# A change to a kernel

A Trainium2 kernel in raw Bass. Each change is traced through the code before it is run; then its result is given, and at the end why.

## The inputs

From the reference program:

~~~python
kernel_name = 'mk_sandwich_d1_jaxref_r4_061a62'
~~~

The reference program's inputs, by name, type and shape:

~~~text
L0_attn_hidden_states: float32 [2, 1024, 512]
L0_attn_w_qkv: float32 [512, 1536]
L0_attn_b_qkv: float32 [1536]
L0_attn_w_proj: float32 [512, 512]
L0_attn_b_proj: float32 [512]
L0_ffn_gate_w: float32 [8, 512]
L0_ffn_w1: float32 [8, 352, 512]
L0_ffn_w2: float32 [8, 512, 352]
L0_ffn_w3: float32 [8, 352, 512]
L0_ffn_sw1: float32 [352, 512]
L0_ffn_sw2: float32 [512, 352]
L0_ffn_sw3: float32 [352, 512]
L0_ffn_expert_bias: float32 [8]
~~~

## The kernel

This version passes the check below. Parts that the changes do not touch are left out, as marked.

~~~python
import math
from contextlib import ExitStack
import numpy as np
import concourse.bass as bass
from concourse import mybir
F32 = mybir.dt.float32
F32R = mybir.dt.float32r
BF16 = mybir.dt.bfloat16
U32 = mybir.dt.uint32
I32 = mybir.dt.int32
ALU = mybir.AluOpType
ACT = mybir.ActivationFunctionType
AXIS = mybir.AxisListType
P = 128
B, S, D = 2, 1024, 512
HEADS, HD = 16, 32
GROUPS = HEADS // 4
STEPS = B * GROUPS
DC = D // P
CH = 512
HALVES = S // CH
CHUNKS = B * HALVES
TT = CH // P
QT = S // P
HID = 352
MT = 3
MROWS = [128, 128, HID - 256]
E = 8
EPS = 1e-5
MASKED = -1e30
QMID = 256
def slopes():
    start = 2.0 ** (-2.0 ** (-(math.log2(HEADS) - 3)))
    return np.array([start * start ** i for i in range(HEADS)], np.float32)
def listed():
    e, n = np.arange(E), np.arange(8)
    return np.concatenate([e, TS + REGION * e, np.tile(TS * n, E),
                           (n[None, :] <= e[:, None]).reshape(-1), np.arange(TILES),
                           E ** np.arange(PACKED)]).astype(np.float32)
# ... lines 40 to 42 left out
    rel = np.where(c <= p, HD * (c - p), MASKED).astype(np.float32)
# ... lines 44 to 56 left out
    def __init__(self, sem, per_turn):
        self.sem, self.per_turn, self.n, self.base = sem, per_turn, 0, 0
    def turn(self, index):
        assert self.n in (0, self.per_turn), self.n
        self.base, self.n = index * self.per_turn, 0
    def start(self, base):
        self.base, self.n = base, 0
    def post(self, ins):
        ins.then_inc(self.sem, 1)
        self.n += 1
    @property
    def count(self):
        return self.base + self.n
    def link(self, eng, ins):
        self.post(ins)
        eng.wait_ge(self.sem, self.count)
SCORE_UNITS = [(pair, qc, j) for pair in range(2) for qc in range(2) for j in range(4 * qc + 4)]
MAX_UNITS = [(h, i) for h in range(4) for k in range(QT // 2) for i in (QT - 1 - k, QT // 2 - 1 - k)]
NS, NM = len(SCORE_UNITS), len(MAX_UNITS)
BATCHES = NS // 2
EARLY = 5
SHIFT_AHEAD = 3
MAX_PER_BATCH = [1, 2, 3, 3, 3, 3, 3, 3, 3, 3, 3, 2]
def spread_maxima():
    at = [[] for _ in range(STEPS * BATCHES)]
    for it in range(1, STEPS):
        end = it * BATCHES - SHIFT_AHEAD
        first, u, counts = end - BATCHES, 0, MAX_PER_BATCH
        if it == 1:
            n, u = end, EARLY
            first, counts = 0, [(NM - u + n - 1 - k) // n for k in range(n)]
        for g, count in zip(range(first, end), counts):
            at[g] += [(it, k) for k in range(u, u + count)]
            u += count
        assert u == NM
    return at
MAX_FROM = 12 - NM // DC
def max_in_a(g, d):
    n = (g - MAX_FROM) * DC + d
    return [n] if n >= 0 else []
def max_bank(u):
    return 2 * (u % 2)
def score_bank(v, e):
    return 3 + 2 * (v % 2) + e
VALUE_BANK = 7
INVERT_AT = 5
SHIFT_BANK, SHIFT_COLS = 2, slice(3 * P, 4 * P)
SHIFT_CLEAR = 1
MAX_AT = spread_maxima()
SHIFT_AT = {it * BATCHES - SHIFT_AHEAD: it for it in range(1, STEPS)}
PROJ_AT = [3, 4, 5, 6]
ROOTS_AT = [17, 22]
def group_of(v):
    pair, qc, _ = SCORE_UNITS[v]
    return 2 * pair + qc
GROUP_LAST = [max(v for v in range(NS) if group_of(v) == g) for g in range(4)]
GROUP_END = {v: g for g, v in enumerate(GROUP_LAST)}
TS = 256
TILES = (2 * B * S + E * (TS - 1)) // TS
REGION = TS + B * S
ROWS = E * REGION + TS
PACKED = 8
WORDS = -(-TILES // PACKED)
LISTED = 8 + E + 64 + 64 + TILES + PACKED
PLAN = [("proj", 1, 0), ("tr", 0, 0), ("tr", 0, 1), ("hilo", 0), ("proj", 1, 1), ("gate", 0),
# ... lines 122 to 135 left out
SEATED = [u for u in PLAN if u[0] in ("tr", "proj", "gate", "logits", "hid", "rank", "count")]
ROOTS = [(0, 0), (0, 1)] + [u[1:] for u in PLAN if u[0] == "root"]
SEATS = 4
RING = 4
G_PARTS = ((slice(0, P), slice(0, MT - 1)), (slice(0, MROWS[-1]), slice(MT - 1, MT)))
def slot(u):
    return SEATED.index(u) % SEATS
def bank(u):
    return 2 * slot(u)
def used(u):
    return SEATED.index(u) + 1
def freed(u):
    return SEATED.index(u) // SEATS + 1
def root_of(c, n):
    return ROOTS.index((c, n)) + 1
def tail_bank(c, t):
    return 4 * (c % 2) + t
A_CHAIN = 3
NORM_AT = 3
def build(nc, x_in, wqkv, bqk, bv, wp, bp, gate, fold, w1, w3, w2, sw1, sw3, sw2, eb,
          rel, pos, slp_in, ident_in, future_in, lists_in, upper_in, out):
    ctx = ExitStack()
    with ctx:
        def sem(name):
            return ctx.enter_context(nc.semaphore(name))
        def place(stack, name, shape, dt):
            return stack.enter_context(nc.sbuf_tensor(name, shape, dt))
        qk_d = nc.dram_tensor("qk_split", (STEPS, 2, 2, P, S), F32, kind="Internal").ap()
        v_d = nc.dram_tensor("v_rows", (CHUNKS, CH, D), F32, kind="Internal").ap()
        att_d = nc.dram_tensor("attended", (CHUNKS, GROUPS, P, CH), F32, kind="Internal").ap()
        x1_d = nc.dram_tensor("after_attention", (CHUNKS, P, TT, D), F32, kind="Internal").ap()
        xs_d = nc.dram_tensor("rows_by_expert", (ROWS, D), BF16, kind="Internal").ap()
        ro_d = nc.dram_tensor("results_by_tile", (TILES * TS, D), BF16, kind="Internal").ap()
        g_d = nc.dram_tensor("shared_hidden", (CHUNKS - 1, 2, P, MT, CH), F32, kind="Internal").ap()
        rec_d = nc.dram_tensor("one_over_sums", (STEPS, 4, S), F32, kind="Internal").ap()
        w13r = place(ctx, "w13r", [P, E, 2, DC, HID], BF16)
        w2r = place(ctx, "w2r", [P, E, MT, D], BF16)
        ident = place(ctx, "ident", [P, P], F32)
        identb = place(ctx, "identb", [P, P], BF16)
# ... lines 175 to 182 left out
        shift = place(ctx, "shift", [P, 4, QT], F32)
# ... lines 184 to 306 left out
        lower_e = lists[:, 80:144].rearrange("p (e f) -> p e f", f=8)
        eights = lists[:, 144 + TILES:144 + TILES + PACKED].rearrange("p (w j) -> p w j", w=1)
        number_s = lists[:, 144:144 + TILES].rearrange("p (s o) -> p s o", o=1)
        ps = ctx.enter_context(nc.psum_tensor("ps", [P, 8, 512], F32))
        wraw_third = [wraw[:, 0, :, :], wraw[:, 1, :, :], wraw_v[:, :, :]]
        ident_loaded = sem("ident_loaded")
        biases_in = sem("biases_in")
# ... lines 314 to 320 left out
        wraw_in = [sem(f"wraw_in{n}") for n in range(3)]
# ... lines 322 to 327 left out
        a_xn = sem("a_xn")
        a_tr = sem("a_tr")
        a_xhi = sem("a_xhi")
        a_xlo = sem("a_xlo")
        a_mm = sem("a_mm")
        a_hi = sem("a_hi")
        a_ev = sem("a_ev")
        qk_stored = [sem(f"qk_stored{n}") for n in range(4)]
        v_stored = [sem(f"v_stored{n}") for n in range(4)]
        b_tab = sem("b_tab")
        b_init = sem("b_init")
        b_rows_init = sem("b_rows_init")
        b_in = [[sem(f"b_in{n}{pair}") for pair in range(2)] for n in range(2)]
        b_vin = [sem(f"b_vin{n}") for n in range(2)]
        b_alibi = sem("b_alibi")
        b_kbias = sem("b_kbias")
        b_s1 = sem("b_s1")
        b_max = sem("b_max")
        b_shift = sem("b_shift")
        b_shT = sem("b_shT")
# ... lines 348 to 416 left out
        def wait_alone(eng, sem, value):
            eng.wait_ge(sem, value)
            eng.sem_inc(waited_alone, 1)
        @block.sync
        def _(sp):
            sp.dma_start(ident[:, :], ident_in).then_inc(ident_loaded, 16)
            wq = wqkv.rearrange("(d p) n -> p d n", p=P)
            x_chunks = x_in.rearrange("b (h t p) n -> (b h) p t n", h=HALVES, p=P)
            qk_chunks = qk_d.rearrange("(b g) t l p (h n) -> b h g t p l n", b=B, h=HALVES)
            def store_a(c, last):
                if not last:
                    wait_alone(sp, a_xn, c + 1)
                    sp.dma_start(x_a[:, :, :], x_chunks[c + 1]).then_inc(ax_in, 16)
                for g in range(12):
                    slot = g % 4
                    sp.wait_ge(a_ev, c * 12 + g + 1)
                    if g < 8:
                        sp.dma_start(qk_chunks[c // HALVES, c % HALVES, g % 4, g // 4],
                                     qk_out[:, slot, :, :].bitcast(F32)).then_inc(qk_stored[slot], 16)
                    else:
                        sp.dma_start(v_d[c, slot * P:(slot + 1) * P, :], v_out[:, slot, :]
                                     ).then_inc(v_stored[slot], 16)
            sp.dma_start(x_a[:, :, :], x_chunks[0]).then_inc(ax_in, 16)
            for third in range(3):
                sp.dma_start(wraw_third[third], wq[:, :, third * D:(third + 1) * D]
                             ).then_inc(wraw_in[third], 16)
            sp.dma_start(pos_b[:, :], pos).then_inc(b_tab, 16)
            sp.dma_start(slp[:, :, :], slp_in.rearrange("g p h -> p g h")).then_inc(b_tab, 16)
            sp.dma_start(bqk_a[:, :], bqk).then_inc(biases_in, 16)
            sp.dma_start(bv_a[:, :], bv).then_inc(biases_in, 16)
            v_steps = v_d.rearrange("(b c) (j p) (g d) -> b g p (c j) d", b=B, p=P, d=P)
            def load_values(it, pair):
                cols = slice(64 * pair, 64 * (pair + 1))
                sp.dma_start(v_st[it % 2][:, :, cols], v_steps[it // GROUPS, it % GROUPS, :, :, cols]
                             ).then_inc(b_vin[it % 2], 16)
            def load_pair(it, pair):
                if it >= 2:
                    sp.wait_ge(b_exp, 2 * ((it - 2) * NS + (pair + 1) * NS // 2))
                heads = slice(2 * pair, 2 * pair + 2)
                for t, dst, halves in ((0, q_st[it % 2], (0, 1, 0)), (1, k_st[it % 2], (0, 0, 1))):
                    for r, l in enumerate(halves):
                        sp.dma_start(dst[HD * r:HD * (r + 1), heads, :].bitcast(F32),
                                     qk_d[it, t, l, 64 * pair:64 * (pair + 1), :]
                                     .rearrange("(h d) n -> d h n", d=HD)).then_inc(b_in[it % 2][pair], 16)
                if it >= 2:
                    sp.wait_ge(b_pv, (it - 2) * NS + (pair + 1) * NS // 2)
                if it:
                    load_values(it, pair)
            def store_rows(it):
                rows = q_st[it % 2][:, :, :].bitcast(F32)
                sp.wait_ge(b_shhi, it + 1)
                sp.dma_start(rows[96:97, :, :].rearrange("p h (i n) -> p (h i) n", n=P),
                             shift_hi[:, :].bitcast(F32)).then_inc(b_rows, 16)
                sp.wait_ge(b_shlo, it + 1)
                sp.dma_start(rows[97:98, :, :].rearrange("p h (i n) -> p (h i) n", n=P),
                             shift_lo[:, :].bitcast(F32)).then_inc(b_rows, 16)
            def store_pair(it, pair):
                sp.wait_ge(b_raw, 4 * it + 2 * pair + 2)
                if pair == 0 and it:
                    sp.wait_ge(b_rec, it)
                for e in range(2):
                    row = 64 * pair + HD * e
                    sp.dma_start(sums[row:row + HD, :],
                                 raw[64 + HD * e:65 + HD * e, pair, :, :]
                                 .rearrange("p c (m n) -> p (c m) n", n=HD)).then_inc(sums_in[pair], 16)
                sp.dma_start(att_by_step(it)[64 * pair:64 * (pair + 1)], raw[0:64, pair, :, :]
                             ).then_inc(att_stored[pair], 16)
            def store_recips(it):
                sp.wait_ge(b_rec, it + 1)
                sp.dma_start(rec_d[it].rearrange("h (m n) -> (h m) n", n=HD), recips[:, :]
                             ).then_inc(recs_out, 16)
            def att_by_step(it):
                return att_d.rearrange("(b c) g p n -> b g p c n", c=HALVES)[it // GROUPS, it % GROUPS]
            with sp.Fori(0, CHUNKS - 1) as c:
                store_a(c, False)
            sp.wait_ge(w_lo_done, 3)
            sp.wait_ge(a_xn, CHUNKS)
            sp.wait_ge(a_tr, CHUNKS * DC)
            for s in range(4):
                sp.wait_ge(qk_stored[s], 16 * 2 * HALVES)
                sp.wait_ge(v_stored[s], 16 * HALVES)
            sp.dma_start(rel_b[:, :], rel).then_inc(b_tab, 16)
            load_pair(0, 0)
            load_pair(0, 1)
            store_a(CHUNKS - 1, True)
            store_rows(0)
            sp.wait_ge(a_mm, 12 * CHUNKS)
            load_values(0, 0)
            load_pair(1, 0)
            load_values(0, 1)
            load_pair(1, 1)
            load_pair(2, 0)
            store_pair(0, 0)
            store_rows(1)
            for s in range(4):
                sp.wait_ge(qk_stored[s], 16 * 2 * CHUNKS)
                sp.wait_ge(v_stored[s], 16 * CHUNKS)
            for it in range(1, STEPS - 2):
                load_pair(it + 1, 1)
                store_pair(it - 1, 1)
# ... lines 517 to 525 left out
            def load_rec(c, r):
                for h in range(4):
                    sp.dma_start(rec_c[HD * h:HD * (h + 1), :, :],
                                 rec_chunks[c // HALVES, c % HALVES, 2 * r:2 * r + 2, h, :]
                                 .partition_broadcast(HD)
                                 ).then_inc(c_rec, 16)
            def load_att(c):
                sp.dma_start(att_c[:, :, :], att_d[c].rearrange("g p n -> p g n")).then_inc(c_att, 16)
# ... lines 534 to 554 left out
            def heads_in(n):
                sp.wait_ge(c_proj, n)
                load_att(n)
                sp.wait_ge(c_mul, GROUPS * n)
                load_rec(n, 0)
            def recips_in(n):
                sp.wait_ge(c_mul, GROUPS * n + 2)
                load_rec(n, 1)
# ... lines 563 to 572 left out
            def residual_out(n):
                sp.wait_ge(c_x1, n + 1)
                sp.dma_start(x1_d[n], x_c[:, :, :]).then_inc(x1_stored, 16)
            def residual_in(n):
                sp.wait_ge(c_xn, n)
                sp.wait_ge(x1_stored, 16 * n)
                sp.dma_start(x_c[:, :, :], x_chunks[n]).then_inc(c_x, 16)
            def store_g(c):
                sp.wait_ge(c_glo, MT * (c + 1))
                for k, g in ((0, g_hi), (1, g_lo)):
                    for rows, tiles in G_PARTS:
                        sp.dma_start(g_d[c, k, rows, tiles, :], g[rows, tiles, :].bitcast(F32)
                                     ).then_inc(g_out, 16)
# ... lines 586 to 606 left out
            def tile_in(s):
                row = sp.value_load(tab_r[0:1, s:s + 1], min_val=0, max_val=ROWS - TS)
                if s >= 3:
                    sp.wait_ge(e_first, MT * (s - 2))
                sp.dma_start_transpose(xsT[:, s % 3, :, :], xs_d[bass.ds(row, TS), :]
                                       ).then_inc(xs_in[s % 3], 16)
            def load_g(c):
                for k, g in ((0, gin_hi[c]), (1, gin_lo[c])):
                    for rows, tiles in G_PARTS:
                        sp.dma_start(g[rows, tiles, :].bitcast(F32), g_d[c, k, rows, tiles, :]
                                     ).then_inc(g_in[c], 16)
            def load_x1(c):
                sp.dma_start(x1_t[c % 2][:, :, :], x1_d[c]).then_inc(f_x1[c % 2], 16)
            def store_y(c, h):
                sp.wait_ge(f_out[h], c + 1)
                sp.dma_start(out_chunks[c, :, 2 * h:2 * h + 2, :],
                             y_t[c % 2][:, 2 * h:2 * h + 2, :]).then_inc(y_stored[c % 2], 16)
# ... lines 624 to 645 left out
        def _(pool):
            pool.dma_start(future[:, :], future_in).then_inc(mask_in, 16)
            pool.dma_start(upper[:, :], upper_in).then_inc(upper_in_place, 16)
            pool.memset(ones_b[:, :], 1.0).then_inc(ones_set, 1)
            pool.memset(empty[:, :, :], 0.0).then_inc(ones_set, 1)
            pool.wait_ge(wraw_in[2], 16)
            for e in range(E):
                pool.dma_start(w13r[:, e, 0, :, :], w1[e].rearrange("(d p) n -> p d n", p=P)
                               ).then_inc(routed_in, 16)
                pool.dma_start(w13r[:, e, 1, :, :], w3[e].rearrange("(d p) n -> p d n", p=P)
                               ).then_inc(routed_in, 16)
                pool.dma_start(w2r[:, e, :, :], w2[e].rearrange("m p n -> p m n")
                               ).then_inc(routed_in, 16)
            pool.wait_ge(ones_set, 2)
            for e in range(E + 1):
                pool.dma_start(xs_d[REGION * e:REGION * e + TS, :].rearrange("(h p) n -> p h n", p=P),
                               empty[:, :, :].to_broadcast([P, TS // P, D])).then_inc(pads_in, 16)
            pool.wait_ge(b_tab, 48)
            pool.wait_ge(a_xn, CHUNKS)
            def alibi_table(it, h):
                if it or h >= 2:
                    wait_alone(pool, b_max, (it * 4 + h - 1) * QT)
                pool.tensor_scalar(alibi[h % 2][:, :], rel_b[:, :], slp[:, it % GROUPS, h:h + 1], None,
                                   ALU.mult).then_inc(b_alibi, 1)
            def tables(it):
                for h in range(2):
                    alibi_table(it, h)
                if it >= 2:
                    wait_alone(pool, b_exp, 2 * NS * (it - 1))
                for h in range(4):
                    last = pool.tensor_scalar(key_bias[it % 2][:, h, :], pos_b[:, 0:8],
                                              slp[:, it % GROUPS, h:h + 1], None, ALU.mult)
                last.then_inc(b_kbias, 1)
                for h in range(2, 4):
                    alibi_table(it, h)
            tables(0)
            pool.wait_ge(b_kbias, 1)
            pool.wait_ge(b_alibi, 4)
            pool.memset(k_st[0][96:98, :, :].bitcast(F32), 1.0).then_inc(b_rows_init, 1)
            pool.wait_ge(a_mm, 12 * CHUNKS)
            pool.wait_ge(b_rows_init, 1)
            pool.memset(ones[:, :], 1.0).then_inc(b_init, 1)
            tables(1)
            pool.wait_ge(b_kbias, 2)
            pool.wait_ge(b_alibi, 8)
            pool.memset(k_st[1][96:98, :, :].bitcast(F32), 1.0).then_inc(b_rows_init, 1)
            pool.wait_ge(b_rows_init, 2)
            for it in range(2, STEPS):
                tables(it)
            def normalise_heads(c):
                for g in range(GROUPS):
                    if g == 0:
                        wait_alone(pool, c_att, 16 * (c + 1))
                    if g % 2 == 0:
                        wait_alone(pool, c_rec, 16 * 4 * (2 * c + g // 2 + 1))
                    pool.tensor_tensor(att_c[:, g, :], att_c[:, g, :], rec_c[:, g % 2, :], ALU.mult
                                       ).then_inc(c_mul, 1)
# ... lines 703 to 745 left out
            def split_w(third):
                act.wait_ge(wraw_in[third], 16)
                act.copy(wqkv_hi[:, :, third * D:(third + 1) * D], wraw_third[third]
                         ).then_inc(w_hi_done, 1)
            def root_a(c):
                act.wait_ge(a_var, c + 1)
                act.activation(std_a[:, :], var_a[:, :], ACT.Sqrt).then_inc(a_std, 1)
            def high_a(c):
                for d in range(DC):
                    act.wait_ge(a_tr, c * DC + d + 1)
                    if d == 0 and not (isinstance(c, int) and c == 0):
                        act.wait_ge(a_mm, c * 12)
                    act.copy(xT_hi_a[:, d, :], ps[:, d, :]).then_inc(a_xhi, 1)
# ... lines 759 to 795 left out
            def shift_rows(it):
                act.wait_ge(b_shT, it + 1)
                if it:
                    act.wait_ge(b_rows, 32 * it)
                act.copy(shift_hi[:, :], ps[0:4 * QT, SHIFT_BANK, SHIFT_COLS]).then_inc(b_shhi, 1)
            def root(n):
                act.wait_ge(c_var, n)
                act.activation(std_c[:, :], var_c[:, :], ACT.Sqrt).then_inc(c_std, 1)
            def copy_out(it, g):
                act.wait_ge(b_pv, it * NS + GROUP_LAST[g] + 1)
                if g % 2 == 0 and it:
                    act.wait_ge(att_stored[g // 2], 16 * it)
                    act.wait_ge(sums_in[g // 2], 32 * it)
                act.copy(raw[:, g // 2, g % 2, :], ps[:, VALUE_BANK, :]).then_inc(b_raw, 1)
# ... lines 810 to 869 left out
            def expert_store(s):
                act.wait_ge(e_act, s + 1)
                act.wait_ge(e_dve, s + 1)
                act.dma_start(ro_d[TS * s:TS * (s + 1), :].rearrange("(h p) n -> p h n", p=P),
                              ro[:, s % 2, :, :]).then_inc(ro_out[s % 2], 16)
            def expert_out(s):
                act.wait_ge(e_down, 2 * s + 1)
                if s >= 2:
                    act.wait_ge(ro_out[s % 2], 16 * (s // 2))
                act.copy(ro[:, s % 2, 0, :], ps[:, 2 * s % 4, :]).then_inc(e_act, 1)
# ... lines 880 to 927 left out
        def _(dve):
            ca = Chain(a_chain, A_CHAIN)
            cc = Chain(c_chain, None)
            def norm_a(c):
                ca.turn(c)
                wait_alone(dve, ax_in, 16 * (c + 1))
                for t in range(TT):
                    last = dve.bn_stats(st_a[:, t, :], x_a[:, t, :])
                ca.post(last)
                wait_alone(dve, a_chain, ca.count)
                for t in range(TT):
                    last = dve.bn_aggr(mv_a[:, t, :], st_a[:, t, :])
                ca.link(dve, last)
                dve.tensor_scalar(var_a[:, :], mv_a[:, :, 1], EPS, None, ALU.add).then_inc(a_var, 1)
                dve.wait_ge(a_std, c + 1)
                ca.link(dve, dve.reciprocal(rstd_a[:, :], std_a[:, :]))
                for t in range(TT):
                    last = dve.tensor_scalar(xn_a[:, t, :], x_a[:, t, :], mv_a[:, t, 0:1],
                                             rstd_a[:, t:t + 1], ALU.subtract, ALU.mult)
                last.then_inc(a_xn, 1)
            def low_a(c):
                for d in range(DC):
                    dve.wait_ge(a_xhi, c * DC + d + 1)
                    dve.tensor_tensor(xT_lo_a[:, d, :], ps[:, d, :], xT_hi_a[:, d, :],
                                      ALU.subtract).then_inc(a_xlo, 1)
            def split_w(third):
                dve.wait_ge(w_hi_done, third + 1)
                dve.tensor_tensor(wqkv_lo[:, :, third * D:(third + 1) * D], wraw_third[third],
                                  wqkv_hi[:, :, third * D:(third + 1) * D], ALU.subtract
                                  ).then_inc(w_lo_done, 1)
            def row_max(it, u):
                h, i = MAX_UNITS[u]
                width = P * (i + 1)
                if u % QT == 0:
                    dve.wait_ge(b_alibi, it * 4 + h + 1)
                if u == 0 and it:
                    dve.wait_ge(b_shift, it)
                wait_alone(dve, b_s1, it * NM + u + 1)
                scores = ps[:, max_bank(u):max_bank(u) + 2, :].rearrange("p a b -> p (a b)")[:, 0:width]
                dve.tensor_tensor_reduce(
                    scores, scores,
                    alibi[h % 2][:, S - width:S], 1.0, -3e38, ALU.add, ALU.max,
                    rowmax[:, h, i:i + 1]).then_inc(b_max, 1)
            def shifts(it):
                dve.wait_ge(b_max, it * NM + NM)
                if it:
                    dve.wait_ge(b_shT, it)
                for h in range(4):
                    last = dve.scalar_tensor_tensor(
                        out=shift[:, h, :], in0=pos_b[:, 8:16], scalar=slp[:, it % GROUPS, h:h + 1],
                        in1=rowmax[:, h, :], op0=ALU.mult, op1=ALU.subtract)
                last.then_inc(b_shift, 1)
            def shift_low(it):
                dve.wait_ge(b_shhi, it + 1)
                dve.tensor_tensor(shift_lo[:, :], ps[0:4 * QT, SHIFT_BANK, SHIFT_COLS], shift_hi[:, :],
                                  ALU.subtract).then_inc(b_shlo, 1)
            def product_out(c, g):
                slot = g % 4
                if g < 8:
                    dve.wait_ge(a_hi, c * 8 + g + 1)
                    dve.scalar_tensor_tensor(
                        out=qk_out[:, slot, 1, :], in0=ps[:, 4 + slot, :],
                        scalar=bqk_a[:, g:g + 1], in1=qk_out[:, slot, 0, :],
                        op0=ALU.add, op1=ALU.subtract).then_inc(a_ev, 1)
                else:
                    dve.wait_ge(a_mm, c * 12 + g + 1)
                    dve.tensor_tensor(v_out[:, slot, :], ps[:, 4 + slot, :], bv_a[:, :],
                                      ALU.add).then_inc(a_ev, 1)
            def dve_a(c):
                for g in range(12):
                    product_out(c, g)
                    if g == NORM_AT:
                        norm_a(c + 1)
                low_a(c + 1)
                for slot in range(4):
                    dve.wait_ge(v_stored[slot], 16 * (c + 1))
            def last_dve_a(c):
                for g in range(12):
                    for d in range(DC):
                        for u in max_in_a(g, d):
                            if u == 0:
                                dve.wait_ge(b_tab, 48)
                            row_max(0, u)
                        if d == 1 and g:
                            product_out(c, g - 1)
                product_out(c, 11)
            norm_a(0)
            split_w(0)
            low_a(0)
            for third in range(1, 3):
                split_w(third)
            with dve.Fori(0, CHUNKS - 1) as c:
                dve_a(c)
            last_dve_a(CHUNKS - 1)
            def invert_sums(it):
                for pair in range(2):
                    dve.wait_ge(sums_in[pair], 32 * (it + 1))
                if it:
                    dve.wait_ge(recs_out, 16 * it)
                dve.reciprocal(recips[:, :], sums[:, :]).then_inc(b_rec, 1)
            shifts(0)
            shift_low(0)
            for u in range(EARLY):
                row_max(1, u)
            for g in range((STEPS - 1) * BATCHES):
# ... lines 1033 to 1040 left out
            def split_low(k):
                dve.wait_ge(c_shi, k + 1)
                dve.tensor_tensor(s13_lo[:, k, :, :], s13_raw[k][:, :, :], s13_hi[:, k, :, :],
                                  ALU.subtract).then_inc(c_slo, 1)
            def gathered():
                wait_alone(dve, c_chain, cc.count)
                for t in range(TT):
                    last = dve.bn_aggr(mv_c[:, t, :], st_c[:, t, :])
                cc.link(dve, last)
                dve.tensor_scalar(var_c[:, :], mv_c[:, :, 1], EPS, None, ALU.add).then_inc(c_var, 1)
            def inverted(n):
                dve.wait_ge(c_std, n)
                cc.link(dve, dve.reciprocal(rstd_c[:, :], std_c[:, :]))
            def normed(t, dst, src):
                return dve.tensor_scalar(dst, src, mv_c[:, t, 0:1], rstd_c[:, t:t + 1],
                                         ALU.subtract, ALU.mult)
# ... lines 1057 to 1244 left out
            def expert_out(s):
                dve.wait_ge(e_down, 2 * s + 2)
                if s >= 2:
                    dve.wait_ge(ro_out[s % 2], 16 * (s // 2))
                dve.tensor_copy(ro[:, s % 2, 1, :], ps[:, (2 * s + 1) % 4, :]).then_inc(e_dve, 1)
# ... lines 1250 to 1308 left out
        def _(pe):
            def split_product(dst, terms, start=True, stop=True):
                for n, (lhsT, rhs) in enumerate(terms):
                    last = pe.matmul(dst, lhsT, rhs, start=start and n == 0,
                                     stop=stop and n == len(terms) - 1)
                return last
            def max_scores(it, u):
                h, i = MAX_UNITS[u]
                width = P * (i + 1)
                if u in (0, NM // 2):
                    pe.wait_ge(b_in[it % 2][u // (NM // 2)], 6 * 16 * (it // 2 + 1))
                if u == SHIFT_CLEAR and it:
                    pe.wait_ge(b_shlo, it)
                if it * NM + u >= 2:
                    pe.wait_ge(b_max, it * NM + u - 1)
                for c in range(0, width, 512):
                    w = min(512, width - c)
                    last = pe.matmul(ps[:, max_bank(u) + c // 512, 0:w],
                                     q_st[it % 2][0:96, h, i * P:(i + 1) * P],
                                     k_st[it % 2][0:96, h, c:c + w], start=True, stop=True)
                last.then_inc(b_s1, 1)
            def transposes_a(c):
                pe.wait_ge(a_xn, c + 1)
                for d in range(DC):
                    for t in range(TT):
                        last = pe.transpose(ps[:, d, t * P:(t + 1) * P],
                                            xn_a[:, t, d * P:(d + 1) * P], ident[:, :])
                    last.then_inc(a_tr, 1)
            def pe_a(c, first, last):
                for g in range(12):
                    if g == 8 and not last:
                        transposes_a(c + 1)
                    if g % 4 == 0 and first:
                        pe.wait_ge(w_lo_done, g // 4 + 1)
                    if not (isinstance(c, int) and c == 0 and g < 4):
                        pe.wait_ge(a_ev, c * 12 + g - 3)
                    for d in range(DC):
                        if g == 0:
                            pe.wait_ge(a_xlo, c * DC + d + 1)
                        if g < 8:
                            hi, lo = (w[:, d, g * P:(g + 1) * P] for w in (wqkv_hi, wqkv_lo))
                            terms = [(hi, xT_hi_a[:, d, :]), (hi, xT_lo_a[:, d, :]),
                                     (lo, xT_hi_a[:, d, :])]
                        else:
                            t = g - 8
                            hi, lo = (w[:, d, t * P:(t + 1) * P] for w in (xT_hi_a, xT_lo_a))
                            terms = [(hi, wqkv_hi[:, d, 2 * D:]), (hi, wqkv_lo[:, d, 2 * D:]),
                                     (lo, wqkv_hi[:, d, 2 * D:])]
                        product = split_product(ps[:, 4 + g % 4, :], terms, start=d == 0,
                                                stop=d == DC - 1)
                        if d == DC - 1:
                            product.then_inc(a_mm, 1)
                        for u in max_in_a(g, d) if last else ():
                            max_scores(0, u)
            pe.wait_ge(ident_loaded, 16)
            transposes_a(0)
            pe_a(0, True, False)
            with pe.Fori(1, CHUNKS - 1) as c:
# ... lines 1367 to 1371 left out
            def scores_of(it, v):
                pair, qc, j = SCORE_UNITS[v]
                q0 = max(P * j, CH * qc)
                width = CH * (qc + 1) - q0
                for e in range(2):
                    h = 2 * pair + e
                    if it * NS + v >= 2:
                        pe.wait_ge(b_exp, (it * NS + v) * 2 + e - 3)
                    last = pe.matmul(ps[:, score_bank(v, e), 0:width],
                                     k_st[it % 2][0:98, h, j * P:(j + 1) * P],
                                     q_st[it % 2][0:98, h, q0:q0 + width], start=True, stop=P * j != q0)
                    if P * j != q0:
                        last.then_inc(b_st, 1)
                if P * j == q0:
                    for e in range(2):
                        pe.matmul(ps[:, score_bank(v, e), 0:P], identb[:, :], future[:, :],
                                  start=False, stop=True).then_inc(b_st, 1)
            def values_of(it, v):
                pair, qc, j = SCORE_UNITS[v]
                g = group_of(v)
                q0 = max(P * j, CH * qc)
                width = CH * (qc + 1) - q0
                if j == 0 and 4 * it + g:
                    pe.wait_ge(b_raw, 4 * it + g)
                for e in range(2):
                    pe.wait_ge(b_exp, (it * NS + v) * 2 + e + 1)
                    h = 2 * pair + e
                    for row, lhsT in ((HD * e, v_st[it % 2][:, j, HD * h:HD * (h + 1)]),
                                      (64 + HD * e, ones[:, :])):
                        last = pe.matmul(ps[row:row + HD, VALUE_BANK, q0 - CH * qc:CH], lhsT,
                                         probs[:, v % 4, e, 0:width], start=j == 0,
                                         stop=j == 4 * qc + 3, tile_position=(0, row))
                last.then_inc(b_pv, 1)
            def project_first(t):
                if t == 0:
                    pe.wait_ge(c_wp, 32)
                    pe.wait_ge(c_mul, GROUPS)
                    pe.wait_ge(b_max, STEPS * NM)
                    pe.wait_ge(b_shlo, STEPS)
                if t == 3:
# ... lines 1412 to 1416 left out
                if t == TT - 1:
                    pe.wait_ge(p_proj, TT)
                    pe.sem_inc(c_proj, 1)
            def transpose_shifts(it):
                pe.wait_ge(b_shift, it + 1)
                pe.transpose(ps[0:4 * QT, SHIFT_BANK, SHIFT_COLS], shift[:, :, :].rearrange("p h i -> p (h i)"),
                             ident[:, :]).then_inc(b_shT, 1)
            def pe_batch(g):
                it, b = divmod(g, BATCHES)
                units = MAX_AT[g]
                if it == STEPS - 1 and b in PROJ_AT:
                    project_first(PROJ_AT.index(b))
                for at in units[0:1]:
                    max_scores(*at)
                if b == 0:
                    pe.wait_ge(b_rows, 32 * (it + 1))
                    pe.wait_ge(b_rows_init, min(it + 1, 2))
                scores_of(it, 2 * b)
                for at in units[1:2]:
                    max_scores(*at)
                scores_of(it, 2 * b + 1)
                if g in SHIFT_AT:
                    transpose_shifts(SHIFT_AT[g])
                for at in units[2:]:
                    max_scores(*at)
                if b == 1:
                    pe.wait_ge(b_vin[it % 2], 32 * (it // 2 + 1))
                    pe.wait_ge(b_init, 1)
                if g:
                    of, last = divmod(g - 1, BATCHES)
                    for v in (2 * last, 2 * last + 1):
                        values_of(of, v)
            transpose_shifts(0)
            for u in range(EARLY):
                max_scores(1, u)
            for g in range(STEPS * BATCHES):
# ... lines 1453 to 1476 left out
            def add_routed(c):
                pe.wait_ge(f_rows[c % 2], 16 * 2 * TT * (c // 2 + 1))
                for t in range(TT):
                    for k in range(2):
                        last = pe.matmul(ps[:, tail_bank(c, t), :], identb[:, :],
                                         res_t[c % 2][:, k, t, :], start=False, stop=k == 1)
                    last.then_inc(f_sum, 1)
# ... lines 1484 to 1605 left out
def kernel(**inputs):
    import concourse.bacc as _bacc
    from concourse.bass_utils import run_bass_kernel_spmd as _run
    get = {k: np.asarray(v) for k, v in inputs.items()}
    pad = MT * P - HID
    def columns(w):
        return np.ascontiguousarray(np.swapaxes(w, -1, -2))
    def rows_padded(w):
        w = columns(w)
        w = np.pad(w, [(0, 0)] * (w.ndim - 2) + [(0, pad), (0, 0)])
        return w.reshape(*w.shape[:-2], MT, P, D)
    b_qkv = get["L0_attn_b_qkv"]
    arrays = {
# ... lines 1619 to 1626 left out
        "fold": np.tile(np.eye(HD, E, dtype=np.float32), (P // HD, 1)),
# ... lines 1628 to 1638 left out
    args = [nc.dram_tensor(f"in_{k}", v.shape, mybir.dt.from_np(v.dtype), kind="ExternalInput").ap()
            for k, v in arrays.items()]
    args.append(nc.dram_tensor("y", (B, S, D), F32, kind="ExternalOutput").ap())
# ... lines 1642 to 1645 left out
~~~

## The check

Each version is built for the chip and then run in the instruction-level simulator with its race detector on. The run must end, and the outputs must be finite and agree with the reference within bounds. A version can fail by a data race, a semaphore race, a deadlock, NaN or inf, wrong values, a read of memory that it has not written, or a refusal by the build. The simulator fills memory that was never written with NaN and refuses most reads of bytes that still belong to an earlier tile.

## Change 1, to the kernel above

~~~diff
--- before.py
+++ after.py
@@ -90,10 +90,10 @@
             u += count
         assert u == NM
     return at
-MAX_FROM = 12 - NM // DC
 def max_in_a(g, d):
-    n = (g - MAX_FROM) * DC + d
-    return [n] if n >= 0 else []
+    slots, n = 10 * DC, g * DC + d - 3
+    return [u for u in range(NM) if u * slots // NM == n]
+FIRST_SHIFT = (11, 2)
 def max_bank(u):
     return 2 * (u % 2)
 def score_bank(v, e):
@@ -105,6 +105,7 @@
 MAX_AT = spread_maxima()
 SHIFT_AT = {it * BATCHES - SHIFT_AHEAD: it for it in range(1, STEPS)}
 PROJ_AT = [3, 4, 5, 6]
+WEIGHTS_AT = {3: (0, 1), 4: (2, 3), 5: (4, 5), 6: (6, 7)}
 ROOTS_AT = [17, 22]
 def group_of(v):
     pair, qc, _ = SCORE_UNITS[v]
@@ -168,6 +169,10 @@
         ro_d = nc.dram_tensor("results_by_tile", (TILES * TS, D), BF16, kind="Internal").ap()
         g_d = nc.dram_tensor("shared_hidden", (CHUNKS - 1, 2, P, MT, CH), F32, kind="Internal").ap()
         rec_d = nc.dram_tensor("one_over_sums", (STEPS, 4, S), F32, kind="Internal").ap()
+        with ExitStack() as first:
+            q_first = place(first, "q_first", [P, 2, 4, S], F32R)
+            k_first = place(first, "k_first", [P, 2, 4, S], F32R)
+            v_first = place(first, "v_first", [P, QT, P], F32)
         w13r = place(ctx, "w13r", [P, E, 2, DC, HID], BF16)
         w2r = place(ctx, "w2r", [P, E, MT, D], BF16)
         ident = place(ctx, "ident", [P, P], F32)
@@ -307,6 +312,12 @@
         lower_e = lists[:, 80:144].rearrange("p (e f) -> p e f", f=8)
         eights = lists[:, 144 + TILES:144 + TILES + PACKED].rearrange("p (w j) -> p w j", w=1)
         number_s = lists[:, 144:144 + TILES].rearrange("p (s o) -> p s o", o=1)
+        def q_of(it):
+            return q_first[:, it, :, :] if it < 2 else q_st[it % 2][:, :, :]
+        def k_of(it):
+            return k_first[:, it, :, :] if it < 2 else k_st[it % 2][:, :, :]
+        def v_of(it):
+            return v_st[it % 2] if it else v_first
         ps = ctx.enter_context(nc.psum_tensor("ps", [P, 8, 512], F32))
         wraw_third = [wraw[:, 0, :, :], wraw[:, 1, :, :], wraw_v[:, :, :]]
         ident_loaded = sem("ident_loaded")
@@ -423,12 +434,16 @@
             wq = wqkv.rearrange("(d p) n -> p d n", p=P)
             x_chunks = x_in.rearrange("b (h t p) n -> (b h) p t n", h=HALVES, p=P)
             qk_chunks = qk_d.rearrange("(b g) t l p (h n) -> b h g t p l n", b=B, h=HALVES)
-            def store_a(c, last):
+            def store_a(c, last, loads=None):
                 if not last:
                     wait_alone(sp, a_xn, c + 1)
                     sp.dma_start(x_a[:, :, :], x_chunks[c + 1]).then_inc(ax_in, 16)
                 for g in range(12):
                     slot = g % 4
+                    if loads:
+                        loads(g)
+                    if last and g == 11:
+                        store_rows(0)
                     sp.wait_ge(a_ev, c * 12 + g + 1)
                     if g < 8:
                         sp.dma_start(qk_chunks[c // HALVES, c % HALVES, g % 4, g // 4],
@@ -447,23 +462,37 @@
             v_steps = v_d.rearrange("(b c) (j p) (g d) -> b g p (c j) d", b=B, p=P, d=P)
             def load_values(it, pair):
                 cols = slice(64 * pair, 64 * (pair + 1))
-                sp.dma_start(v_st[it % 2][:, :, cols], v_steps[it // GROUPS, it % GROUPS, :, :, cols]
+                sp.dma_start(v_of(it)[:, :, cols], v_steps[it // GROUPS, it % GROUPS, :, :, cols]
                              ).then_inc(b_vin[it % 2], 16)
+            def load_heads(it, pair, n):
+                t, r = divmod(n, 3)
+                l = ((0, 1, 0), (0, 0, 1))[t][r]
+                dst = (q_of, k_of)[t](it)
+                sp.dma_start(dst[HD * r:HD * (r + 1), 2 * pair:2 * pair + 2, :].bitcast(F32),
+                             qk_d[it, t, l, 64 * pair:64 * (pair + 1), :]
+                             .rearrange("(h d) n -> d h n", d=HD)).then_inc(b_in[it % 2][pair], 16)
             def load_pair(it, pair):
-                if it >= 2:
+                if it >= 4:
                     sp.wait_ge(b_exp, 2 * ((it - 2) * NS + (pair + 1) * NS // 2))
-                heads = slice(2 * pair, 2 * pair + 2)
-                for t, dst, halves in ((0, q_st[it % 2], (0, 1, 0)), (1, k_st[it % 2], (0, 0, 1))):
-                    for r, l in enumerate(halves):
-                        sp.dma_start(dst[HD * r:HD * (r + 1), heads, :].bitcast(F32),
-                                     qk_d[it, t, l, 64 * pair:64 * (pair + 1), :]
-                                     .rearrange("(h d) n -> d h n", d=HD)).then_inc(b_in[it % 2][pair], 16)
-                if it >= 2:
+                for n in range(6):
+                    load_heads(it, pair, n)
+                if it >= 3:
                     sp.wait_ge(b_pv, (it - 2) * NS + (pair + 1) * NS // 2)
-                if it:
-                    load_values(it, pair)
+                load_values(it, pair)
+            def first_loads(it):
+                def loads(g):
+                    if it == 0 and g == 1:
+                        for s in range(4):
+                            sp.wait_ge(qk_stored[s], 16 * 2 * HALVES)
+                            sp.wait_ge(v_stored[s], 16 * HALVES)
+                    if it and g in (0, 1):
+                        load_values(0, g)
+                    turns = {0: (), 1: (0, 1)} if it == 0 else {}
+                    for n in turns.get(g, (g,)):
+                        load_heads(it, n // 6, n % 6)
+                return loads
             def store_rows(it):
-                rows = q_st[it % 2][:, :, :].bitcast(F32)
+                rows = q_of(it).bitcast(F32)
                 sp.wait_ge(b_shhi, it + 1)
                 sp.dma_start(rows[96:97, :, :].rearrange("p h (i n) -> p (h i) n", n=P),
                              shift_hi[:, :].bitcast(F32)).then_inc(b_rows, 16)
@@ -487,30 +516,21 @@
                              ).then_inc(recs_out, 16)
             def att_by_step(it):
                 return att_d.rearrange("(b c) g p n -> b g p c n", c=HALVES)[it // GROUPS, it % GROUPS]
-            with sp.Fori(0, CHUNKS - 1) as c:
+            with sp.Fori(0, CHUNKS - 2) as c:
                 store_a(c, False)
             sp.wait_ge(w_lo_done, 3)
-            sp.wait_ge(a_xn, CHUNKS)
-            sp.wait_ge(a_tr, CHUNKS * DC)
+            sp.dma_start(rel_b[:, :], rel).then_inc(b_tab, 16)
+            store_a(CHUNKS - 2, False, first_loads(0))
+            store_a(CHUNKS - 1, True, first_loads(1))
+            sp.wait_ge(a_mm, 12 * CHUNKS)
             for s in range(4):
-                sp.wait_ge(qk_stored[s], 16 * 2 * HALVES)
-                sp.wait_ge(v_stored[s], 16 * HALVES)
-            sp.dma_start(rel_b[:, :], rel).then_inc(b_tab, 16)
-            load_pair(0, 0)
-            load_pair(0, 1)
-            store_a(CHUNKS - 1, True)
-            store_rows(0)
-            sp.wait_ge(a_mm, 12 * CHUNKS)
-            load_values(0, 0)
-            load_pair(1, 0)
-            load_values(0, 1)
-            load_pair(1, 1)
+                sp.wait_ge(qk_stored[s], 16 * 2 * CHUNKS)
+                sp.wait_ge(v_stored[s], 16 * CHUNKS)
+            load_values(1, 0)
+            load_values(1, 1)
             load_pair(2, 0)
             store_pair(0, 0)
             store_rows(1)
-            for s in range(4):
-                sp.wait_ge(qk_stored[s], 16 * 2 * CHUNKS)
-                sp.wait_ge(v_stored[s], 16 * CHUNKS)
             for it in range(1, STEPS - 2):
                 load_pair(it + 1, 1)
                 store_pair(it - 1, 1)
@@ -648,8 +668,7 @@
             pool.dma_start(upper[:, :], upper_in).then_inc(upper_in_place, 16)
             pool.memset(ones_b[:, :], 1.0).then_inc(ones_set, 1)
             pool.memset(empty[:, :, :], 0.0).then_inc(ones_set, 1)
-            pool.wait_ge(wraw_in[2], 16)
-            for e in range(E):
+            def routed_weights(e):
                 pool.dma_start(w13r[:, e, 0, :, :], w1[e].rearrange("(d p) n -> p d n", p=P)
                                ).then_inc(routed_in, 16)
                 pool.dma_start(w13r[:, e, 1, :, :], w3[e].rearrange("(d p) n -> p d n", p=P)
@@ -657,6 +676,9 @@
                 pool.dma_start(w2r[:, e, :, :], w2[e].rearrange("m p n -> p m n")
                                ).then_inc(routed_in, 16)
             pool.wait_ge(ones_set, 2)
+            pool.memset(k_first[96:98, :, :, :].bitcast(F32), 1.0).then_inc(b_rows_init, 1)
+            pool.wait_ge(b_rows_init, 1)
+            pool.wait_ge(wraw_in[2], 16)
             for e in range(E + 1):
                 pool.dma_start(xs_d[REGION * e:REGION * e + TS, :].rearrange("(h p) n -> p h n", p=P),
                                empty[:, :, :].to_broadcast([P, TS // P, D])).then_inc(pads_in, 16)
@@ -667,31 +689,38 @@
                     wait_alone(pool, b_max, (it * 4 + h - 1) * QT)
                 pool.tensor_scalar(alibi[h % 2][:, :], rel_b[:, :], slp[:, it % GROUPS, h:h + 1], None,
                                    ALU.mult).then_inc(b_alibi, 1)
-            def tables(it):
-                for h in range(2):
-                    alibi_table(it, h)
+            def biases(it):
                 if it >= 2:
                     wait_alone(pool, b_exp, 2 * NS * (it - 1))
                 for h in range(4):
                     last = pool.tensor_scalar(key_bias[it % 2][:, h, :], pos_b[:, 0:8],
                                               slp[:, it % GROUPS, h:h + 1], None, ALU.mult)
                 last.then_inc(b_kbias, 1)
+            def tables(it):
+                for h in range(2):
+                    alibi_table(it, h)
+                biases(it)
                 for h in range(2, 4):
                     alibi_table(it, h)
             tables(0)
-            pool.wait_ge(b_kbias, 1)
-            pool.wait_ge(b_alibi, 4)
-            pool.memset(k_st[0][96:98, :, :].bitcast(F32), 1.0).then_inc(b_rows_init, 1)
+            for h in range(2):
+                alibi_table(1, h)
+            biases(1)
+            pool.wait_ge(b_kbias, 2)
+            pool.wait_ge(b_alibi, 6)
             pool.wait_ge(a_mm, 12 * CHUNKS)
-            pool.wait_ge(b_rows_init, 1)
             pool.memset(ones[:, :], 1.0).then_inc(b_init, 1)
-            tables(1)
-            pool.wait_ge(b_kbias, 2)
-            pool.wait_ge(b_alibi, 8)
-            pool.memset(k_st[1][96:98, :, :].bitcast(F32), 1.0).then_inc(b_rows_init, 1)
-            pool.wait_ge(b_rows_init, 2)
+            pool.wait_ge(b_init, 1)
+            for n in range(2):
+                pool.memset(k_st[n][96:98, :, :].bitcast(F32), 1.0).then_inc(b_rows_init, 1)
+                pool.wait_ge(b_rows_init, n + 2)
+            for h in range(2, 4):
+                alibi_table(1, h)
             for it in range(2, STEPS):
                 tables(it)
+                if it in WEIGHTS_AT:
+                    for e in WEIGHTS_AT[it]:
+                        routed_weights(e)
             def normalise_heads(c):
                 for g in range(GROUPS):
                     if g == 0:
@@ -991,6 +1020,8 @@
                         op0=ALU.add, op1=ALU.subtract).then_inc(a_ev, 1)
                 else:
                     dve.wait_ge(a_mm, c * 12 + g + 1)
+                    if isinstance(c, int):
+                        dve.wait_ge(v_stored[slot], 16 * c)
                     dve.tensor_tensor(v_out[:, slot, :], ps[:, 4 + slot, :], bv_a[:, :],
                                       ALU.add).then_inc(a_ev, 1)
             def dve_a(c):
@@ -999,8 +1030,9 @@
                     if g == NORM_AT:
                         norm_a(c + 1)
                 low_a(c + 1)
-                for slot in range(4):
-                    dve.wait_ge(v_stored[slot], 16 * (c + 1))
+                if not isinstance(c, int):
+                    for slot in range(4):
+                        dve.wait_ge(v_stored[slot], 16 * (c + 1))
             def last_dve_a(c):
                 for g in range(12):
                     for d in range(DC):
@@ -1010,14 +1042,18 @@
                             row_max(0, u)
                         if d == 1 and g:
                             product_out(c, g - 1)
+                        if (g, d) == (11, 0):
+                            shifts(0)
+                shift_low(0)
                 product_out(c, 11)
             norm_a(0)
             split_w(0)
             low_a(0)
             for third in range(1, 3):
                 split_w(third)
-            with dve.Fori(0, CHUNKS - 1) as c:
+            with dve.Fori(0, CHUNKS - 2) as c:
                 dve_a(c)
+            dve_a(CHUNKS - 2)
             last_dve_a(CHUNKS - 1)
             def invert_sums(it):
                 for pair in range(2):
@@ -1025,8 +1061,6 @@
                 if it:
                     dve.wait_ge(recs_out, 16 * it)
                 dve.reciprocal(recips[:, :], sums[:, :]).then_inc(b_rec, 1)
-            shifts(0)
-            shift_low(0)
             for u in range(EARLY):
                 row_max(1, u)
             for g in range((STEPS - 1) * BATCHES):
@@ -1324,9 +1358,13 @@
                 for c in range(0, width, 512):
                     w = min(512, width - c)
                     last = pe.matmul(ps[:, max_bank(u) + c // 512, 0:w],
-                                     q_st[it % 2][0:96, h, i * P:(i + 1) * P],
-                                     k_st[it % 2][0:96, h, c:c + w], start=True, stop=True)
+                                     q_of(it)[0:96, h, i * P:(i + 1) * P],
+                                     k_of(it)[0:96, h, c:c + w], start=True, stop=True)
                 last.then_inc(b_s1, 1)
+            def transpose_shifts(it):
+                pe.wait_ge(b_shift, it + 1)
+                pe.transpose(ps[0:4 * QT, SHIFT_BANK, SHIFT_COLS], shift[:, :, :].rearrange("p h i -> p (h i)"),
+                             ident[:, :]).then_inc(b_shT, 1)
             def transposes_a(c):
                 pe.wait_ge(a_xn, c + 1)
                 for d in range(DC):
@@ -1360,6 +1398,8 @@
                             product.then_inc(a_mm, 1)
                         for u in max_in_a(g, d) if last else ():
                             max_scores(0, u)
+                        if last and (g, d) == FIRST_SHIFT:
+                            transpose_shifts(0)
             pe.wait_ge(ident_loaded, 16)
             transposes_a(0)
             pe_a(0, True, False)
@@ -1378,8 +1418,8 @@
                     if it * NS + v >= 2:
                         pe.wait_ge(b_exp, (it * NS + v) * 2 + e - 3)
                     last = pe.matmul(ps[:, score_bank(v, e), 0:width],
-                                     k_st[it % 2][0:98, h, j * P:(j + 1) * P],
-                                     q_st[it % 2][0:98, h, q0:q0 + width], start=True, stop=P * j != q0)
+                                     k_of(it)[0:98, h, j * P:(j + 1) * P],
+                                     q_of(it)[0:98, h, q0:q0 + width], start=True, stop=P * j != q0)
                     if P * j != q0:
                         last.then_inc(b_st, 1)
                 if P * j == q0:
@@ -1396,7 +1436,7 @@
                 for e in range(2):
                     pe.wait_ge(b_exp, (it * NS + v) * 2 + e + 1)
                     h = 2 * pair + e
-                    for row, lhsT in ((HD * e, v_st[it % 2][:, j, HD * h:HD * (h + 1)]),
+                    for row, lhsT in ((HD * e, v_of(it)[:, j, HD * h:HD * (h + 1)]),
                                       (64 + HD * e, ones[:, :])):
                         last = pe.matmul(ps[row:row + HD, VALUE_BANK, q0 - CH * qc:CH], lhsT,
                                          probs[:, v % 4, e, 0:width], start=j == 0,
@@ -1417,10 +1457,6 @@
                 if t == TT - 1:
                     pe.wait_ge(p_proj, TT)
                     pe.sem_inc(c_proj, 1)
-            def transpose_shifts(it):
-                pe.wait_ge(b_shift, it + 1)
-                pe.transpose(ps[0:4 * QT, SHIFT_BANK, SHIFT_COLS], shift[:, :, :].rearrange("p h i -> p (h i)"),
-                             ident[:, :]).then_inc(b_shT, 1)
             def pe_batch(g):
                 it, b = divmod(g, BATCHES)
                 units = MAX_AT[g]
@@ -1430,7 +1466,7 @@
                     max_scores(*at)
                 if b == 0:
                     pe.wait_ge(b_rows, 32 * (it + 1))
-                    pe.wait_ge(b_rows_init, min(it + 1, 2))
+                    pe.wait_ge(b_rows_init, max(1, min(it, 3)))
                 scores_of(it, 2 * b)
                 for at in units[1:2]:
                     max_scores(*at)
@@ -1446,7 +1482,6 @@
                     of, last = divmod(g - 1, BATCHES)
                     for v in (2 * last, 2 * last + 1):
                         values_of(of, v)
-            transpose_shifts(0)
             for u in range(EARLY):
                 max_scores(1, u)
             for g in range(STEPS * BATCHES):
~~~

### Trace

**Step 1. The diff in order.**
- `max_in_a` spreads the 32 step-0 maxima over the last chunk. `FIRST_SHIFT = (11, 2)` and `WEIGHTS_AT` are new.
- `q_first`, `k_first`, `v_first` are placed in a stack that closes before `w13r`, `w2r`. `q_of`, `k_of`, `v_of` choose between them and `q_st`, `k_st`, `v_st`.
- SP: `store_a` takes `loads`; `store_rows(0)` moves to g = 11; `load_pair` limits become `it >= 4` and `it >= 3`; `first_loads` is new; the `rel_b` load comes earlier (b_in, b_vin, b_tab, b_rows).
- Pool: routed weights move to steps 3 to 6; `k_first` memset is new; the `k_st` memsets come after a_mm (b_rows_init).
- DVE: v_stored waits move into `product_out`; chunk 2 is unrolled; `shifts(0)` and `shift_low(0)` move into the last chunk.
- PE: operands go through the helpers; `transpose_shifts(0)` is at (11, 2); the b_rows_init count changes.

**Step 2. Space and reuse.** `q_first` and `k_first` are 2*4*1024*4 = 32768 bytes each and `v_first` is 8*128*4 = 4096, in all 69632. `w13r` is 8*2*4*352*2 = 45056 and `w2r` is 8*3*512*2 = 24576, also 69632, so the overlay fits with no growth. Can a weight DMA overtake a reader? `routed_weights` first runs after `tables(3)`, where `wait_alone(pool, b_exp, 2 * NS * (it - 1))` is 96: every exp of steps 0 and 1. The last scores of step 1 come behind `values_of(0, ...)` on PE, and matmuls complete in program order, so the readers of all three buffers are finished.

**Step 3. Maxima schedule.** `u * 40 // 32 == 4g + d - 3`. u = 0 falls at (0, 3), u = 16 at n = 20, which is (5, 3), and u = 31 at n = 38, which is (10, 1). All 32 appear. Banks 0 to 3 also hold the transposes. At (0, 3) PE has passed `pe.wait_ge(a_xlo, c * DC + d + 1)` = 16, so ACT and DVE have read all four banks. This order holds.

**Step 4. First shift.** DVE at (11, 0) waits for b_max 32 and posts b_shift 1. PE at (11, 2) waits for that, then writes bank 2, whose last maximum has been read. The open product is in bank 4 + 3 = 7, so no group is disturbed. `shift_low(0)` waits for b_shhi, and `max_scores(1, 1)`, the next writer of bank 2, waits for b_shlo 1. Could SP and DVE wait on each other? SP at g = 11 runs `store_rows(0)` before a_ev 48; DVE runs `shift_low(0)` before `product_out(c, 11)`, whose v_stored[3] ≥ 48 comes from chunk 2. No cycle appears in the printed lines. ACT's place for `shift_rows(0)` is left out.

**Step 5. Loops and chains.** DVE's loop runs c = 0, 1, then `dve_a(2)` with an int. `norm_a(3)` gives `turn(3)`, base 9, and the three posts agree with A_CHAIN. With int c, `product_out` waits for v_stored[slot] ≥ 16*c: 32 for chunk 2, 48 for chunk 3. That replaces the dropped end wait before `v_out` is overwritten.

**Step 6. Head loads.** In chunk 2, g = 1 loads n = 0, 1 and g = 2..11 load n = g: 12 DMAs, six per pair, so b_in[0][pair] reaches 96. In chunk 3, g = 0..11 load step 1. Sources lie in batch 0, chunks 0 and 1; SP waits for qk_stored ≥ 64 and v_stored ≥ 32 at g = 1. One chunk-2 store in slot 0 is already issued then. Whether ACT waited for the earlier slot-0 stores before refilling `qk_out` is in the left-out lines of act_a.

**Step 7. Pool counts.** The memsets give b_rows_init 1 (`k_first`), 2, 3. PE waits for `max(1, min(it, 3))`: 1, 1, 2, 3 for steps 0 to 3. Before a_mm 48 Pool needs b_max 8, 16, 24, 32, all reached by (10, 1). `alibi_table(1, 2)` with b_max 40 comes after, so no hang. `k_st[0]` is written later than before, after a_mm. The placement of `rel_b`, whose load lost the a_xn and a_tr waits, is left out.

**Step 8. Shared b_in.** Can step 2's head loads meet step 0's wait? `load_pair(2, 0)` now issues with no b_exp wait, but SP first waits for a_mm 48. PE posts that after (10, 1), beyond its b_in[0] waits at u = 0 and u = 16. For b_in[1], step 3's loads follow `store_pair(0, 1)`, which waits for b_raw 4; PE has then issued all step-1 maxima (finished by batch 8). Both are ordered.

**Step 9. Shared b_vin.** The same question for values. `load_values(0, 0)` and `load_values(0, 1)` issue at g = 0, 1 of chunk 3, adding 32 to b_vin[0]. After the phase, SP issues `load_values(1, 0)` and `load_values(1, 1)` on b_vin[1], then `load_pair(2, 0)`. Its guard is now `if it >= 3: sp.wait_ge(b_pv, ...)`, so with it = 2 it goes straight to `load_values(2, 0)`, which adds 16 to b_vin[2 % 2] = b_vin[0].

PE's step-0 wait is `pe.wait_ge(b_vin[it % 2], 32 * (it // 2 + 1))` = 32, at b == 1 of batch 1. What orders that wait before SP's third increment? SP has passed a_mm 48, a_ev 48, and the qk_stored and v_stored totals. PE posts a_mm 48 before `max_scores(1, ...)` and before batch 0, so nothing tells SP that PE is past batch 1. `store_pair(0, 0)`, with b_raw 2, stands after the load. No SP wait names b_vin either.

Thus three DMAs, 48 increments, can be under way on b_vin[0] while PE waits for 32. "DMA: Bandwidth & Descriptors" in the Trainium skill warns of this: engines finish independently, so with DMAs sharing a semaphore a later one's increments can fill an earlier one's count. Removing the old `it >= 2` guard (b_pv ≥ 12, posted after PE's wait) took away the order. The destination itself (`v_st[0]`, not `v_first`) is free, so only the semaphore is at fault.

**Step 10. Could the store waits close it?** Chunk-3 stores follow the step-0 value loads on the same SP queue, and their strongly ordered increments land after earlier writes of that engine. That makes stale bytes unlikely on the chip, but it gives no semaphore relation between SP's new increment and PE's wait. b_vin[1] is safe: step 3's values wait for b_pv ≥ 36, after PE's wait in step 1.

**Step 11. Weighing.** The overlay, maxima, shift and Pool counts close on printed lines. The unguarded +16 on b_vin[0] against the wait for 32 holds on every schedule as a missing order, and should be met first. Hidden placements of `rel_b`, `shift_hi` and `shift_lo` leave a smaller chance of a data race. Values would probably be right. The forecast is a semaphore race report.

Verdict before the run: it fails with a semaphore race (chance of passing: 22 in 100).

### Result

The version passed the check.

## Why change 1 passed

A near version failed with a data race:

~~~text
PsumBankConflict: PSUM bank conflict (core 0): PE WRITE(ps) and the earlier Activation READ(ps) both use PSUM bank 1, partitions 0-31, and nothing orders them: the earlier instruction is Activation instruction #46 and engine PE is only synchronized with Activation instructions through #45.
Prior Instruction I-1628 : ACT TensorCopy wait:S[a_tr]>=R[Activation_tmp_1625] out=[dt.float32r@xT_hi_a_set+512:[[2048, 128], [1, 512]]] in=[dt.float32@ps_set+512:[[4096, 128], [1, 512]]]  update:S[a_xhi]++1
[cut]
~~~

From that version to this one (the hunks that bear on the fault; 5 others are left out):

~~~diff
--- before.py
+++ after.py
@@ -92,5 +92,5 @@
     return at
 def max_in_a(g, d):
-    slots, n = 11 * DC, g * DC + d
+    slots, n = 10 * DC, g * DC + d - 3
     return [u for u in range(NM) if u * slots // NM == n]
 FIRST_SHIFT = (11, 2)
~~~

The easiest place to break is the start of the step-0 maxima, because `max_scores` writes banks 0 to 2 while those banks still hold the last chunk's transposes. Unit 0 is (head 0, i = 7), of width 1024, so it writes banks 0 and 1.

With `slots, n = 10 * DC, g * DC + d - 3`, unit 0 falls at (0, 3). By then PE has passed `pe.wait_ge(a_xlo, c * DC + d + 1)` for d = 3, that is 16. Each `a_xlo` increment follows DVE's wait on `a_xhi`, so ACT's copies and DVE's subtractions of all four banks are complete.

The near version had `11 * DC, g * DC + d`, which puts unit 0 at (0, 0), behind `a_xlo` 13 only. That covers bank 0. The message names ACT's read of `ps_set+512` (bank 1) as instruction #46, with PE synchronized through #45: the d = 1 copy.

The deciding rule is in the message and the PSUM page: two engines on one bank and quadrant need an order.

The shared `b_vin[0]` also holds, likely because SP waits for the chunk-3 `v_stored` totals before `load_pair(2, 0)`.

On a chip. No chip run of this version is shown, and a pass in the simulator leaves that open.

The trace in hindsight. The forecast was wrong. Step 9 went wrong over `load_values(2, 0)`. It demanded an order between PE's wait for 32 and the third increment, which is more than safety needs. It is enough that the first two value loads have fully counted before the third is issued.

SP issues those two at g = 0 and 1 of chunk 3, then the stores at g = 8 to 11, then `sp.wait_ge(v_stored[s], 16 * CHUNKS)`, and only then `load_pair(2, 0)`. Loads and stores both have 128 as their slowest dimension, so each uses 16 engines. By the DMA page a semaphore increment lands only after every earlier write of that engine. The full store count therefore puts `b_vin[0]` at 32 beforehand.

Step 10 held this fact but dismissed it as giving "no semaphore relation". That the checker credits the same order is likely, not shown by a message. Step 3 closed the bank hazard correctly.

To carry over. When DMAs share a semaphore, check whether the issuer has already waited on a later DMA of the same queue that covers the same 16 engines before calling the next increment a race. When PE work moves earlier into banks being evacuated, compare every bank its first unit writes with the read count PE has waited for.
